# A change to a kernel

A Trainium2 kernel in raw Bass. Each change is traced through the code before it is run; then its result is given, and at the end why.

## The inputs

From the reference program:

~~~python
kernel_name = 'mk_flamingo_gated_d1_seqx_r8_f0e491'
~~~

The reference program's inputs, by name, type and shape:

~~~text
x: float32 [4, 256, 256]
ctx_512: float32 [4, 256, 64]
g_xattn: float32 [1]
g_ffn: float32 [1]
L0_xattn_q_norm_w: float32 [256]
L0_xattn_k_norm_w: float32 [64]
L0_xattn_w_out: float32 [256, 256]
L0_ffn_wq: float32 [256, 2048]
L0_ffn_bq: float32 [2048]
L0_ffn_wk: float32 [256, 2048]
L0_ffn_bk: float32 [2048]
L0_ffn_wv: float32 [256, 2048]
L0_ffn_bv: float32 [2048]
L0_ffn_wo: float32 [2048, 256]
L0_ffn_bo: float32 [256]
L0_ffn_ln1_w: float32 [256]
L0_ffn_ln1_b: float32 [256]
L0_ffn_ln2_w: float32 [256]
L0_ffn_ln2_b: float32 [256]
L0_ffn_w_gate: float32 [256, 4]
L0_ffn_we1: float32 [4, 256, 256]
L0_ffn_be1: float32 [4, 256]
L0_ffn_we2: float32 [4, 256, 256]
L0_ffn_be2: float32 [4, 256]
~~~

## The kernel

This version passes the check below. Parts that the changes do not touch are left out, as marked.

~~~python
from contextlib import ExitStack
import numpy as np
import concourse.bass as bass
from concourse import mybir
F32 = mybir.dt.float32
F32R = mybir.dt.float32r
BF16 = mybir.dt.bfloat16
I32 = mybir.dt.int32
ALU = mybir.AluOpType
ACT = mybir.ActivationFunctionType
AX = mybir.AxisListType
P = 128
B, S, D = 4, 256, 256
NT = B * S // P
KT = D // P
# ... lines 16 to 19 left out
H, HD = 16, 128
NP = H // 2
U = 2 * B
NU = NP * U
# ... lines 24 to 29 stand in the diff
C_ID, C_MASK, C_XCOS, C_XSIN, C_RCOSQ, C_RSINQ, C_RCOSK, C_RSINK, C_TIE = 0, 128, 384, 416, 448, 704, 960, 1216, 1472
C_END = 1488
# ... lines 32 to 38 stand in the diff
        def ps(name, shape=(P, 512), dt=F32):
            return stack.enter_context(nc.psum_tensor(name, list(shape), dt))
        def sem(name):
            return stack.enter_context(nc.semaphore(name))
        x_sb = sb("x_sb", [P, NT, D])
        ctx_sb = sb("ctx_sb", [P, NT, 64])
# ... lines 45 to 49 left out
        w_out_sb = sb("w_out_sb", [P, KT, D])
        w_gate_sb = sb("w_gate_sb", [P, KT, E])
        be2_sb = sb("be2_sb", [E, D])
        yacc = sb("yacc", [P, NT, D])
        hH = sb("hH", [P, KT, NT * P], F32R)
        hL = sb("hL", [P, KT, NT * P], F32R)
        mv = sb("mv", [P, NT, 2])
        bnst = sb("bnst", [P, NT, 6])
        small = sb("small", [P, 160])
# ... lines 59 to 66 left out
        woL = sb("woL", [P, 2, D], F32R)
# ... lines 68 to 71 left out
        QT = sb("QT", [P, 4, NT * P])
        V = sb("V", [P, NT, 256])
# ... lines 74 to 78 left out
        o_parts = sb("o_parts", [P, 2, 1024], F32R)
        oH = o_parts[:, 0, :].rearrange("p (m r n) -> p m r n", m=2, r=2)
# ... lines 81 to 86 stand in the diff
        we2L = weL[:, 2048:4096].rearrange("p (e n) -> p e n", e=NE)
        G = sb("G", [P, 2, 512])
# ... lines 89 to 91 left out
        combT = sb("combT", [E, NT, P])
        qn = sb("qn", [P, 2, D])
        kpack = V[:, :, :].rearrange("p t n -> p (t n)").bitcast(BF16).rearrange("p (n s d) -> p n s d", s=XS, d=XD)
        qpack = sb("qpack", [P, 2, 2, 8, XS, XD], BF16)
        kT = sb("kT", [P, B, XG, 256], BF16)
        qT = qk_room[:, :, :].rearrange("p a n -> p (a n)").bitcast(BF16).rearrange("p (x t h n) -> p x t h n", x=2, t=2, h=8)
# ... lines 98 to 106 stand in the diff
        rden = sb("rden", [P, 2, XH])
        WKC = sb("WKC", [P, 2, 64])
        WKS = sb("WKS", [P, 2, 64])
        kf = yacc[:, 0:2, :].rearrange("p t n -> p (t n)").rearrange("p (t n) -> p t n", t=NT)
        kf2 = yacc[:, 2:4, :].rearrange("p t n -> p (t n)").rearrange("p (t n) -> p t n", t=NT)
        kr = yacc[:, 4:6, :].rearrange("p t n -> p (t n)").rearrange("p (t n) -> p t n", t=NT)
        nh = sb("nh", [P, 2, D])
        hT = sm[:, :, :].rearrange("p a n -> p (a n)")[:, 0:512].rearrange("p (k n) -> p k n", k=KT)
        bank = [ps(f"bank{n}") for n in range(8)]
        S_B = bank[0:2]
        PT_B = bank[2:4]
        O_B = bank[4:6]
        M_B = bank[6:8]
        ident = cst_sb[:, C_ID:C_ID + P]
        ident_bf = bf_sb[:, 0:P]
        mask_bf = bf_sb[:, P:2 * P]
# ... lines 123 to 129 stand in the diff
        s = {n: sem(n) for n in names.split()}
        def wait(eng, name, value):
            eng.wait_ge(s[name], value)
        x_v = x.rearrange("b (t p) d -> p (b t) d", p=P)
        ctx_v = ctx_in.rearrange("b (t p) d -> p (b t) d", p=P)
# ... lines 135 to 138 left out
        M6, M7 = [("Q", 0, 0, 0), ("Q", 0, 0, 1)], [("K", b) for b in range(B)]
        for b in range(B):
            M6 += [("Q", b, 1, 0), ("Q", b, 1, 1)] + ([("OT", b - 1)] if b else [])
            M6 += [("Q", b + 1, 0, 0), ("Q", b + 1, 0, 1)] if b + 1 < B else []
            M7 += [("PJ", b), ("NT", b)]
        M6 += [("OT", B - 1)]
# ... lines 145 to 152 stand in the diff
                step(0, j)
            with eng.Fori(1, NP - peeled) as i:
                for j in range(U):
                    step(i, j)
            for i in range(NP - peeled, NP):
                for j in range(U):
                    step(i, j)
            for j in range(4):
                step(NP, j)
        def unit(i, j, lag):
            if not isinstance(i, int):
# ... lines 164 to 169 left out
        def pt_copy(eng, p):
            eng.wait_ge(s["pt_pe"], p + 1)
            if p >= 2:
                eng.wait_ge(s["pv_pe"], p - 1)
            copy = eng.tensor_copy if eng is nc.vector else eng.copy
            copy(PTs[:, p % 2, :], PT_B[p % 2][:, :]).then_inc(s[copier(p)[0]], 1)
        h2T = QT[:, 0:2, :]
        bank_bf = [bank[n][:, :].bitcast(BF16) for n in (6, 7)]
        block = stack.enter_context(nc.Block())
        @block.sync
        def _(sp):
            sp.dma_start(cst_sb[:, :], cst).then_inc(s["d_cst"], 16)
            sp.dma_start(ctx_sb[:, :, :], ctx_v).then_inc(s["d_ctx"], 16)
            sp.dma_start(rows_sb[:, :], rows.to_broadcast([P, R_END])).then_inc(s["d_rows"], 16)
            for b in range(B):
                sp.dma_start(x_sb[:, 2 * b:2 * b + 2, :], x_v[:, 2 * b:2 * b + 2, :]).then_inc(s[f"d_x{b}"], 16)
            sp.dma_start(cols_sb[:, :], cols).then_inc(s["d_cols"], 16)
# ... lines 187 to 197 stand in the diff
            sp.wait_ge(s["wo_ready"], 1)
            sp.dma_start(stgo[:, :, :], wo[1]).then_inc(s["d_wo"], 16)
            def swap(n, q):
                sp.wait_ge(s["chunk_f"], n + 1)
                sp.dma_start(qk_sw[0:64, q, :], qk_f[64:128, q, :]).then_inc(s[f"d_sw{q}"], 16)
                sp.dma_start(qk_sw[64:128, q, :], qk_f[0:64, q, :]).then_inc(s[f"d_sw{q}"], 16)
            for n in range(LEAD):
                swap(n, n % 2)
            def step(i, j):
                if unit(i, j, -LEAD):
                    swap(U * i + j + LEAD, j % 2)
            steps(sp, step)
            for b in range(B):
                sp.wait_ge(s["c_fin"], b + 1)
                sp.dma_start(out_v[:, 2 * b:2 * b + 2, :], yacc[:, 2 * b:2 * b + 2, :]).then_inc(s["d_out"], 16)
            sp.wait_ge(s["d_out"], 16 * B)
        @block.gpsimd
        def _(pool):
            seq = [0]
            def link(ins):
                seq[0] += 1
                ins.then_inc(s["pool_seq"], 1)
                pool.wait_ge(s["pool_seq"], seq[0])
# ... lines 221 to 242 left out
            def prep(b, X):
                if X == 0:
                    pool.wait_ge(s["qn_ready"], b + 1)
                if b:
                    pool.wait_ge(s["m6_pe"], m6["Q", b - 1, X, 1] + 1)
                qv = qn[:, :, X * P:(X + 1) * P]
                q4 = qv.rearrange("p t (h d) -> p t h d", d=XD)
                g4 = qf2[:, :].rearrange("p (t h d) -> p t h d", t=2, d=XD)
                w4 = WS[:, X, :, :].rearrange("p t (h d) -> p t h d", d=XD)
                pool.tensor_tensor(qf[:, :].rearrange("p (t n) -> p t n", t=2), qv, WC[:, X, :, :], ALU.mult)
                for t in range(2):
                    pool.tensor_tensor(g4[:, t, :, 0:8], q4[:, t, :, 8:16], w4[:, t, :, 0:8], ALU.mult)
                    last = pool.tensor_tensor(g4[:, t, :, 8:16], q4[:, t, :, 0:8], w4[:, t, :, 8:16], ALU.mult)
                link(last)
                link(pool.tensor_tensor(qf[:, :], qf[:, :], qf2[:, :], ALU.add))
                part = qpack[:, X, :, :, :, :].rearrange("p t h s d -> p (t h) s d")
                f = qf[:, :].rearrange("p (n d) -> p n d", d=XD)
                r = qr[:, :].rearrange("p (n d) -> p n d", d=XD)
                link(pool.tensor_copy(part[:, :, 0, :], f))
                link(pool.tensor_tensor(r, f, part[:, :, 0, :], ALU.subtract))
                link(pool.tensor_copy(part[:, :, 3, :], r))
                link(pool.tensor_tensor(r, r, part[:, :, 3, :], ALU.subtract))
                pool.tensor_copy(part[:, :, 6, :], r).then_inc(s["q_parts"], 1)
                pool.wait_ge(s["q_parts"], 2 * b + X + 1)
            def low_qk(c, p):
                r, k = divmod(c, 2)
                col = B_BQ + 16 * k + 2 * p + r
                pool.tensor_copy(qk_bias[:, c:c + 1], cols_sb[:, bass.ds(col, 1)]).then_inc(s["wqk_bias"], 1)
                pool.wait_ge(s["wqk_half"], 4 * p + c + 1)
                pool.tensor_tensor(wqkL[:, c], stg[:, k, :, r * HD:(r + 1) * HD], wqkH[:, c].bitcast(F32),
                                   ALU.subtract).then_inc(s["wqk_ready"], 1)
            def low_v(p):
                pool.wait_ge(s["wv_half"], p + 1)
                pool.tensor_tensor(wvL[:, :, :], stg[:, W_V, :, :], wvH[:, :, :].bitcast(F32), ALU.subtract).then_inc(s["wv_ready"], 1)
            def low_o(p):
                pool.wait_ge(s["wo_half"], p + 1)
                pool.tensor_tensor(woL[:, :, :], stgo[:, :, :], woH[:, :, :].bitcast(F32), ALU.subtract).then_inc(s["wo_ready"], 1)
            prep(0, 0)
            prep(0, 1)
            pool.wait_ge(s["d_ctx"], 16)
            for b in range(B):
# ... lines 284 to 289 stand in the diff
                r, k = divmod(c, 2)
                pool.tensor_copy(wqkH[:, c], stg[:, k, :, r * HD:(r + 1) * HD]).then_inc(s["wqk_half"], 1)
                low_qk(c, 0)
            pool.tensor_copy(wvH[:, :, :], stg[:, W_V, :, :]).then_inc(s["wv_half"], 1)
            low_v(0)
# ... lines 295 to 311 stand in the diff
                pool.wait_ge(s["hH_ready"], b + 1)
                cut = slice(256 * b, 256 * (b + 1))
                pool.tensor_tensor(hL[:, :, cut], hT[:, :, :], hH[:, :, cut].bitcast(F32), ALU.subtract).then_inc(s["h_ready"], 1)
            def rope_sin(sw_count, q, k):
                pool.wait_ge(s[f"d_sw{q}"], sw_count)
# ... lines 317 to 324 stand in the diff
                    rope_sin(32 * (4 * i + (j + LEAD) // 2 + 1), j % 2, j % 2)
                if more and j < 4:
                    low_qk(j, i + 1)
                if j == 3 and not (isinstance(i, int) and (i == 0 or i >= NP)):
# ... lines 329 to 334 stand in the diff
                cut = slice(256 * b, 256 * (b + 1))
                pool.tensor_tensor(hL[:, :, cut], h2T[:, :, cut], hH[:, :, cut].bitcast(F32), ALU.subtract).then_inc(s["c_h"], 1)
            for n in range(2 * NE):
                c, m = divmod(n, NE)
# ... lines 339 to 342 left out
                pool.tensor_copy(GH[:, (n // 2) % 2, n % 2, :], G[:, n % 2, :]).then_inc(s["c_gH"], 1)
        @block.scalar
        def _(act):
            act.wait_ge(s["d_ctx"], 16)
            for t in range(NT):
                ins = act.activation(kf2[:, t, :], ctx_sb[:, t, :], ACT.Square, accum_out=small[:, 8 + t:9 + t])
                ins.then_inc(s["ssk_done"], 1)
            act.wait_ge(s["d_rows"], 16)
            act.activation(small[:, 96:98], rows_sb[:, R_GX:R_GX + 2], ACT.Tanh).then_inc(s["tanh_done"], 1)
            def q_evac(b, X, t):
                n = m6["Q", b, X, t]
                act.wait_ge(s["m6_pe"], n + 1)
                act.activation(qT[:, X, t, :, :].rearrange("p h n -> p (h n)"), bank_bf[0][:, :], ACT.Copy).then_inc(s["m6_free"], 1)
            def o_evac(b):
                act.wait_ge(s["m6_pe"], m6["OT", b] + 1)
                act.activation(onT[:, :, :, :].rearrange("p k t n -> p (k t n)"), bank[6][:, :], ACT.Copy).then_inc(s["m6_free"], 1)
            def h_high(b):
                act.wait_ge(s["hT_ready"], b + 1)
                act.activation(hH[:, :, 256 * b:256 * (b + 1)], hT[:, :, :], ACT.Copy).then_inc(s["hH_ready"], 1)
            q_evac(0, 0, 0)
            q_evac(0, 0, 1)
            for p in range(NPX):
# ... lines 365 to 372 left out
                                         ACT.Exp, bias=nxm[:, p % 2, n:n + 1])
# ... lines 374 to 390 stand in the diff
                    act.wait_ge(s["rope_done"], n - 1)
# ... lines 392 to 397 stand in the diff
                q = j % 2
                more = not (isinstance(i, int) and i >= NP - 1)
# ... lines 400 to 408 left out
                if unit(i, j, -LEAD):
# ... lines 410 to 412 left out
                if unit(i, j, 1):
# ... lines 414 to 416 left out
                    act.activation(PTs[:, 1 - q, 0:384], bank[2][:, 0:384], ACT.Copy).then_inc(s["b_ptcopy"], 1)
                if unit(i, j, 2):
# ... lines 419 to 421 left out
                    act.activation(oH[:, ((j - 2) // 2) % 2, q, :], bank[3][:, 0:256], ACT.Copy).then_inc(s["b_oH"], 1)
                if more and j < 4:
# ... lines 424 to 426 left out
                    act.activation(wqkH[:, j], stg[:, k, :, r * HD:(r + 1) * HD], ACT.Copy).then_inc(s["wqk_half"], 1)
                if j == 3 and not (isinstance(i, int) and (i == 0 or i >= NP)):
                    act.wait_ge(s["d_wo"], 16 * (i + 1))
                    act.wait_ge(s["b_wo"], 4 * i)
                    act.activation(woH[:, :, :], stgo[:, :, :], ACT.Copy).then_inc(s["wo_half"], 1)
# ... lines 432 to 440 stand in the diff
                    act.dma_start(stg[:, :, :, :], wqkv[bass.ds(i + 2, 1)].rearrange("a p w k n -> (a p) w k n")).then_inc(s["d_wqkv"], 16)
            steps(act, step, 2)
            for b in range(B):
                act.wait_ge(s["c_hT"], b + 1)
                act.activation(hH[:, :, 256 * b:256 * (b + 1)], h2T[:, :, 256 * b:256 * (b + 1)], ACT.Copy).then_inc(s["c_hH"], 1)
# ... lines 446 to 449 left out
            for n in range(2 * NE):
                c, m = divmod(n, NE)
# ... lines 452 to 454 left out
                act.activation(G[:, n % 2, :], bank[n % 2][:, :], ACT.Gelu,
                               bias=cols_sb[:, B_BE1 + m:B_BE1 + m + 1]).then_inc(s["c_gelu"], 1)
        @block.vector
        def _(dve):
            seq = [0]
            def link(ins):
# ... lines 461 to 480 stand in the diff
            for t in range(NT):
                if t % 2 == 0:
                    dve.wait_ge(s[f"d_x{t // 2}"], 16)
                ins = dve.bn_stats(bnst[:, t, :], x_sb[:, t, :])
            link(ins)
            for t in range(NT):
                ins = dve.bn_aggr(mv[:, t, :], bnst[:, t, :])
            link(ins)
# ... lines 489 to 508 stand in the diff
                ins = dve.tensor_scalar(kr[:, t, :], ctx_sb[:, t, :], small[:, 40 + t:41 + t], XD ** -0.5, ALU.mult, ALU.mult)
# ... lines 510 to 519 left out
            link(dve.tensor_tensor(kf[:, :, :], kf[:, :, :], kf2[:, :, :], ALU.add))
# ... lines 521 to 539 left out
            for b in range(B):
                dve.wait_ge(s["m7_pe"], m7["K", b] + 1)
                dve.tensor_copy(kT[:, b, :, :].rearrange("p g n -> p (g n)"), bank_bf[1][:, :]).then_inc(s["m7_free"], 1)
            def norm_out(b):
# ... lines 544 to 548 left out
                for t in range(2):
                    o = O_B[t][:, 0:XH * VW].rearrange("p (h d) -> p h d", d=VW)
# ... lines 551 to 581 stand in the diff
                                            cols_sb[:, bias + k:bias + k + 1], ALU.mult, ALU.add)
                return ins
            def hidden_t(b):
                dve.wait_ge(s["m7_pe"], m7["NT", b] + 1)
                if b == 0:
                    dve.wait_ge(s["d_cols"], 16)
                else:
                    dve.wait_ge(s["h_ready"], b)
# ... lines 590 to 596 stand in the diff
                dve.wait_ge(s["s_pe"], p + 1)
                if p >= 2:
# ... lines 599 to 621 stand in the diff
                dve.tensor_tensor(QT[:, c, cols_].rearrange("p (b t) -> p b t", b=2), qk_f[:, q, :].rearrange("p (b t) -> p b t", b=2),
                                  cst_sb[:, col:col + 256].unsqueeze(1).to_broadcast([P, 2, 256]), ALU.mult).then_inc(s["chunk_cos"], 1)
            def rope_add(n, q, c, cols_):
                dve.wait_ge(s["chunk_sw"], n + 1)
                dve.wait_ge(s["chunk_cos"], n + 1)
                dve.tensor_tensor(QT[:, c, cols_], QT[:, c, cols_], qk_sw[:, q, :], ALU.add).then_inc(s["rope_done"], 1)
            def v_out(m, b, p):
                dve.wait_ge(s["v_pe"], m + 1)
# ... lines 630 to 643 stand in the diff
                q = j % 2
                if unit(i, j, 0):
# ... lines 646 to 648 left out
                    dve.memset(small[:, 111:112], 0.0)
                    dve.tensor_tensor_reduce(sm[:, q, 0:P], S_B[q][:, 0:P], cst_sb[:, C_MASK + P:C_MASK + 256], 1.0, 3e38,
                                             ALU.add, ALU.min, nm[:, q, 0:1])
                    dve.tensor_tensor_reduce(sm[:, q, P:3 * P], S_B[q][:, P:3 * P], cst_sb[:, C_MASK:C_MASK + 256], 1.0, 3e38,
                                             ALU.add, ALU.min, nm[:, q, 1:2]).then_inc(s["b_max"], 1)
                if unit(i, j, -4):
                    rope_add(T + 4, q, j % 4, groups[(j + 4) // 4 % 2])
# ... lines 656 to 658 left out
                if j % 2 == 1 and unit(i, j, 5):
# ... lines 660 to 663 left out
                    dve.tensor_tensor(y, y, bank[7][:, :], ALU.add).then_inc(s["b_yadd"], 1)
# ... lines 665 to 673 left out
                if unit(i, j, 2):
                    dve.wait_ge(s["b_oH"], T - 1)
                    h = oH[:, ((j - 2) // 2) % 2, q, :]
                    dve.tensor_tensor(oL[:, ((j - 2) // 2) % 2, q, :], bank[3][:, 0:256], h.bitcast(F32), ALU.subtract).then_inc(s["b_oL"], 1)
# ... lines 678 to 701 left out
            dve.tensor_tensor(V3(32), V3(0), Gt(96, 8).unsqueeze(2).to_broadcast([P, NT, E]), ALU.subtract).then_inc(s["c_gmax"], 1)
# ... lines 703 to 724 left out
            dve.tensor_tensor(Gt(392, 8), Gt(384, 8), Gt(376, 8), ALU.subtract).then_inc(s["c_gdiff"], 1)
# ... lines 726 to 731 left out
            dve.tensor_tensor(Gt(0, 32), Gt(120, 32), Gt(152, 32), ALU.add).then_inc(s["c_comb"], 1)
            dve.wait_ge(s["c_combT_pe"], 1)
            dve.tensor_copy(combT[:, 0:4, :].rearrange("p t n -> p (t n)"), bank[2][0:E, :])
            dve.tensor_copy(combT[:, 4:8, :].rearrange("p t n -> p (t n)"), bank[3][0:E, :]).then_inc(s["c_combT"], 1)
            for b in range(B):
                dve.wait_ge(s["c_be"], b + 1)
                y = yacc[:, 2 * b:2 * b + 2, :].rearrange("p t n -> p (t n)")
                dve.tensor_tensor(y, y, bank[6 + b % 2][:, :], ALU.add).then_inc(s["c_init"], 1)
            dve.wait_ge(s["c_init"], B)
            def low(n):
                dve.wait_ge(s["c_gH"], n + 1)
                dve.tensor_tensor(GL[:, (n // 2) % 2, n % 2, :], G[:, n % 2, :], GH[:, (n // 2) % 2, n % 2, :].bitcast(F32),
                                  ALU.subtract).then_inc(s["c_gL"], 1)
            def accumulate(m):
# ... lines 746 to 755 left out
                if e == E - 1:
                    dve.wait_ge(s["c_acc"], 2 * m + 2)
                    for b in range(2 * c, 2 * c + 2):
                        y = yacc[:, 2 * b:2 * b + 2, :].rearrange("p t n -> p (t n)")
                        xb = x_sb[:, 2 * b:2 * b + 2, :].rearrange("p t n -> p (t n)")
                        dve.scalar_tensor_tensor(y, y, small[:, 97:98], xb, ALU.mult, ALU.add).then_inc(s["c_fin"], 1)
# ... lines 762 to 767 left out
        def _(pe):
# ... lines 769 to 771 left out
            for b in range(B):
                if b:
                    pe.wait_ge(s["m7_free"], b)
# ... lines 775 to 778 left out
                ins.then_inc(s["m7_pe"], 1)
            def q_turn(b, X, t):
                n = m6["Q", b, X, t]
                pe.wait_ge(s["qpack_ready"], 2 * b + X + 1)
                if n:
                    pe.wait_ge(s["m6_free"], n)
# ... lines 785 to 787 left out
            def out_turn(b):
                n = m6["OT", b]
                pe.wait_ge(s["on_ready"], b + 1)
                pe.wait_ge(s["m6_free"], n)
                for k in range(KT):
                    for t in range(2):
                        ins = pe.transpose(bank[6][:, (2 * k + t) * P:(2 * k + t + 1) * P], on[:, t, k * P:(k + 1) * P], ident)
                ins.then_inc(s["m6_pe"], 1)
            def out_project(b):
                n = m7["PJ", b]
                pe.wait_ge(s["m6_free"], m6["OT", b] + 1)
                pe.wait_ge(s["m7_free"], n)
                if b == 0:
                    pe.wait_ge(s["d_wout"], 16)
                for t in range(2):
                    for k in range(KT):
                        ins = pe.matmul(bank[7][:, 256 * t:256 * (t + 1)], onT[:, k, t, :], w_out_sb[:, k, :], start=(k == 0), stop=(k == 1))
                ins.then_inc(s["m7_pe"], 1)
            def norm_turn(b):
                n = m7["NT", b]
                pe.wait_ge(s["nh_ready"], b + 1)
                pe.wait_ge(s["m7_free"], n)
                for k in range(KT):
                    for t in range(2):
                        ins = pe.transpose(bank[7][:, (2 * k + t) * P:(2 * k + t + 1) * P], nh[:, t, k * P:(k + 1) * P], ident)
                ins.then_inc(s["m7_pe"], 1)
            def x_scores(p):
# ... lines 815 to 817 left out
                pe.wait_ge(s["m6_free"], m6["Q", b, k // 6, 1] + 1)
                if p == 0:
                    pe.wait_ge(s["m7_free"], B)
# ... lines 821 to 826 left out
            def x_turn(p):
                pe.wait_ge(s["s_exp"], p + 1)
                if p >= 2:
                    pe.wait_ge(s[copier(p - 2)[0]], copier(p - 2)[1])
                for n in range(4):
                    ins = pe.transpose(PT_B[p % 2][:, n * P:(n + 1) * P], PR[:, p % 2, n * P:(n + 1) * P], ident)
                ins.then_inc(s["pt_pe"], 1)
            def x_values(p):
                b, k = divmod(p, XP)
                g, t, heads = piece(k)
                pe.wait_ge(s[copier(p)[0]], copier(p)[1])
                if p == 0:
                    pe.wait_ge(s["va_ready"], 1 + B)
                if k == 0 and b:
                    pe.wait_ge(s["on_ready"], b)
                for n, h in enumerate(heads):
                    for kt in range(t + 1):
                        ins = pe.matmul(O_B[t][:, h * VW:(h + 1) * VW], PTs[:, p % 2, (n * (t + 1) + kt) * P:(n * (t + 1) + kt + 1) * P],
                                        vA[:, 2 * b + kt, g, :], start=(kt == 0), stop=(kt == t))
# ... lines 846 to 872 stand in the diff
                for (aH, aL), (bH, bL) in pairs:
# ... lines 874 to 877 left out
            def project_qk(n, q, c, g, guard):
                if guard:
                    pe.wait_ge(s["chunk_f"], n - 1)
                cut = slice(512 * g, 512 * (g + 1))
                three(O_B[q][:, :], [((wqkH[:, c, k, :], wqkL[:, c, k, :]), (hH[:, k, cut], hL[:, k, cut])) for k in range(KT)]).then_inc(s["chunk_pe"], 1)
            def project_v(m, b, guard):
                if guard:
                    pe.wait_ge(s["v_ready"], m)
                for t in range(2):
# ... lines 887 to 902 stand in the diff
                if unit(i, j, 0):
# ... lines 904 to 907 left out
                    kt_ = QT[:, 2 * r + 1, 256 * b:256 * (b + 1)]
                    pe.matmul(S_B[q][:, 0:P], QT[:, 2 * r, 256 * b:256 * b + P], kt_[:, 0:P], start=True, stop=True)
                    pe.matmul(S_B[q][:, P:3 * P], QT[:, 2 * r, 256 * b + P:256 * (b + 1)], kt_, start=True, stop=True).then_inc(s["b_s"], 1)
                if unit(i, j, -LEAD):
                    if 2 <= j < 6:
                        pe.wait_ge(s["wqk_ready"], 4 * (i + 1) + j - 2 + 1)
                    c, g = chunk_at(j)
                    project_qk(T + LEAD, q, c, g, True)
# ... lines 916 to 922 left out
                if unit(i, j, 2):
# ... lines 924 to 930 left out
                    pe.matmul(bank[3][:, P:256], V[:, 2 * b + 1, r * HD:(r + 1) * HD], PTs[:, q, 256:384], start=False, stop=True).then_inc(s["b_pv"], 1)
                if v_event(i, j):
                    m = (j + 3) // 2
                    pe.wait_ge(s["wv_ready"], i + m // B + 1)
# ... lines 935 to 960 left out
            def middle(n):
# ... lines 962 to 966 left out
                cut = slice(512 * c, 512 * (c + 1))
                three(bank[n % 2][:, :], [((we1H[:, k, m * P:(m + 1) * P], we1L[:, k, m * P:(m + 1) * P]), (hH[:, k, cut], hL[:, k, cut])) for k in range(KT)]).then_inc(s["c_mid"], 1)
            def expert_out(m):
                c, e = divmod(m, E)
                pe.wait_ge(s["c_gL"], 2 * m + 2)
                for hf in range(2):
                    if m:
                        pe.wait_ge(s["c_acc"], 2 * (m - 1) + hf + 1)
                    for t in range(2):
                        cut = slice((2 * hf + t) * P, (2 * hf + t + 1) * P)
# ... lines 977 to 982 stand in the diff
            for n in range(NT):
                ins = pe.transpose(bank[2 + n // 4][0:E, (n % 4) * P:(n % 4 + 1) * P], gate[:, E * n:E * (n + 1)], ident)
            ins.then_inc(s["c_combT_pe"], 1)
            pe.wait_ge(s["c_combT"], 1)
            for b in range(B):
                if b >= 2:
                    pe.wait_ge(s["c_init"], b - 1)
                for t in range(2):
                    ins = pe.matmul(bank[6 + b % 2][:, 256 * t:256 * (t + 1)], combT[:, 2 * b + t, :], be2_sb[:, :], start=True, stop=True)
                ins.then_inc(s["c_be"], 1)
            pe.wait_ge(s["c_init"], B)
            for n in range(2, 2 * NE):
# ... lines 995 to 1021 left out
def kernel(**inputs):
# ... lines 1023 to 1026 left out
    def kxn(m, n):
        return m.reshape(n, P, *m.shape[1:]).swapaxes(0, 1)
    def col(v):
        return v.reshape(-1, P).T
    def pairs(m):
        return m.reshape(KT, P, NP, 256).transpose(2, 1, 0, 3)
    c = constants()
    arrays = {
        "x": a["x"],
        "ctx": a["ctx_512"],
        "cst": c,
        "cols": np.concatenate([col(w["bq"]), col(w["bk"]), col(w["ln1_w"]), col(w["ln1_b"]), col(w["ln2_w"]),
                                col(w["ln2_b"]), col(w["be1"])], 1),
        "rows": np.concatenate([a["L0_xattn_q_norm_w"], a["L0_xattn_k_norm_w"], w["bo"], a["g_xattn"], a["g_ffn"]])[None],
        "bv": w["bv"][None],
        "wqkv": np.stack([pairs(w["wq"]), pairs(w["wk"]), pairs(w["wv"])], 2),
        "wo": w["wo"].reshape(NP, 2, P, D).swapaxes(1, 2),
# ... lines 1044 to 1051 stand in the diff
    for name, v in arrays.items():
        args.append(nc.dram_tensor(name, v.shape, mybir.dt.from_np(v.dtype), kind="ExternalInput").ap())
    args.append(nc.dram_tensor("out_y", (B, S, D), F32, kind="ExternalOutput").ap())
    build_kernel(nc, *args)
    r = run_bass_kernel_spmd(nc, [arrays], core_ids=[0])
    return r.results[0]["out_y"]
~~~

## The check

Each version is built for the chip and then run in the instruction-level simulator with its race detector on. The run must end, and the outputs must be finite and agree with the reference within bounds. A version can fail by a data race, a semaphore race, a deadlock, NaN or inf, wrong values, a read of memory that it has not written, or a refusal by the build. The simulator fills memory that was never written with NaN and refuses most reads of bytes that still belong to an earlier tile.

## Change 1, to the kernel above

~~~diff
--- before.py
+++ after.py
@@ -24,6 +24,7 @@
 LEAD = 6
 E, I, IT = 4, 256, 2
 NE = E * IT
+WE_CUT = (KT * E * I + NE * D) // NP
 BIG = 1e30
 EPS = 1e-5
 RSQRT_SEED = 1597463007.0
@@ -32,7 +33,7 @@
 B_BQ, B_BK, B_L1W, B_L1B, B_L2W, B_L2B, B_BE1, B_END = 0, 16, 32, 34, 36, 38, 40, 48
 R_QW, R_KW, R_BO, R_GX, R_GF, R_END = 0, 256, 320, 576, 577, 578
 W_Q, W_K, W_V = 0, 1, 2
-def build_kernel(nc, x, ctx_in, cst, cols, rows, bv, wqkv, wo, w_out_t, w_gate, be2, we1, we2, out):
+def build_kernel(nc, x, ctx_in, cst, cols, rows, bv, wqkv, wo, w_out_t, w_gate, be2, we, out):
     with ExitStack() as stack:
         def sb(name, shape, dt=F32):
             return stack.enter_context(nc.sbuf_tensor(name, shape, dt))
@@ -81,6 +82,7 @@
         oL = o_parts[:, 1, :].rearrange("p (m r n) -> p m r n", m=2, r=2)
         weH = sb("weH", [P, 4096], F32R)
         weL = sb("weL", [P, 4096], F32R)
+        stge = sb("stge", [P, WE_CUT])
         we1H = weH[:, 0:2048].rearrange("p (k n) -> p k n", k=KT)
         we1L = weL[:, 0:2048].rearrange("p (k n) -> p k n", k=KT)
         we2H = weH[:, 2048:4096].rearrange("p (e n) -> p e n", e=NE)
@@ -98,9 +100,7 @@
         vA = sb("vA", [P, NT, XG, VW])
         WC = sb("WC", [P, 2, 2, P])
         WS = sb("WS", [P, 2, 2, P])
-        qf = sb("qf", [P, 256])
-        qf2 = sb("qf2", [P, 256])
-        qr = sb("qr", [P, 256])
+        qf, qf2, qr = G[:, 0, 0:256], G[:, 0, 256:512], G[:, 1, 0:256]
         on = sb("on", [P, 2, D])
         onT = sb("onT", [P, KT, 2, P])
         nxm = sb("nxm", [P, 2, 4])
@@ -123,7 +123,7 @@
         names = """d_x0 d_x1 d_x2 d_x3 d_ctx d_cst d_cols d_rows d_bv d_wout d_small d_wqkv d_wo d_we d_sw0 d_sw1 d_out
         bf_ready dve_seq pool_seq ssk_done wtab_ready va_ready qn_ready q_parts qpack_ready kpack_ready
         m6_pe m7_pe m6_free m7_free s_pe s_max s_exp pt_pe pt_copy_act pt_copy_dve pv_pe on_ready tanh_done
-        nh_ready yacc_init hT_ready hH_ready h_ready we_ready
+        nh_ready yacc_init hT_ready hH_ready h_ready we_half we_ready
         wqk_ready wqk_half wqk_bias wv_ready wv_half wo_ready wo_half b_recip c_gmax c_gexp c_gdiff chunk_pe chunk_f chunk_cos chunk_sw rope_done
         b_s b_max b_exp b_norm b_pt b_ptcopy b_pv b_oH b_oL b_wo b_yadd v_pe v_ready
         c_nh c_tr c_hT c_hH c_h c_logit c_comb c_combT_pe c_combT c_be c_init c_mid c_gelu c_gH c_gL c_exp_pe c_acc c_fin"""
@@ -145,8 +145,10 @@
         m6 = {e: n for n, e in enumerate(M6)}
         m7 = {e: n for n, e in enumerate(M7)}
         NPX = XP * B
+        def copied_by_act(p):
+            return p % 3 != 0
         def copier(p):
-            by_act = [n % 3 == 2 for n in range(p + 1)]
+            by_act = [copied_by_act(n) for n in range(p + 1)]
             return ("pt_copy_act", sum(by_act)) if by_act[p] else ("pt_copy_dve", p + 1 - sum(by_act))
         def steps(eng, step, peeled=1):
             for j in range(U):
@@ -187,11 +189,10 @@
             sp.dma_start(stg[:, :, :, :], wqkv[0]).then_inc(s["d_wqkv"], 16)
             sp.dma_start(stgo[:, :, :], wo[0]).then_inc(s["d_wo"], 16)
             sp.dma_start(w_out_sb[:, :, :], w_out_t).then_inc(s["d_wout"], 16)
+            sp.dma_start(stge[:, :], we[0]).then_inc(s["d_we"], 16)
             sp.dma_start(w_gate_sb[:, :, :], w_gate).then_inc(s["d_small"], 16)
             sp.dma_start(be2_sb[:, :], be2).then_inc(s["d_small"], 16)
             sp.dma_start(bv_sb[:, :], bv.to_broadcast([P, H * HD])).then_inc(s["d_bv"], 16)
-            sp.dma_start(QT[:, 0:2, :].rearrange("p c n -> p (c n)"), we1).then_inc(s["d_we"], 16)
-            sp.dma_start(QT[:, 2:4, :].rearrange("p c n -> p (c n)"), we2).then_inc(s["d_we"], 16)
             sp.wait_ge(s["wv_ready"], 1)
             sp.wait_ge(s["wqk_ready"], 4)
             sp.dma_start(stg[:, :, :, :], wqkv[1]).then_inc(s["d_wqkv"], 16)
@@ -284,6 +285,10 @@
                 pool.tensor_copy(vA[:, 2 * b:2 * b + 2, :, 0:XD].rearrange("p t g d -> p (t g) d"), ctx_sb[:, 2 * b:2 * b + 2, :].rearrange("p t (g d) -> p (t g) d", d=XD)).then_inc(s["va_ready"], 1)
             prep(1, 0)
             prep(1, 1)
+            prep(2, 0)
+            prep(2, 1)
+            prep(3, 0)
+            prep(3, 1)
             pool.wait_ge(s["d_wqkv"], 16)
             pool.wait_ge(s["d_cols"], 16)
             for c in range(4):
@@ -295,17 +300,7 @@
             pool.wait_ge(s["d_wo"], 16)
             pool.tensor_copy(woH[:, :, :], stgo[:, :, :]).then_inc(s["wo_half"], 1)
             low_o(0)
-            prep(2, 0)
-            prep(2, 1)
-            pool.wait_ge(s["d_we"], 32)
-            qt_flat = QT[:, :, :].rearrange("p c n -> p (c n)")
-            for a in range(0, 4096, 1024):
-                link(pool.tensor_copy(weH[:, a:a + 1024], qt_flat[:, a:a + 1024]))
-                pool.tensor_tensor(weL[:, a:a + 1024], qt_flat[:, a:a + 1024],
-                                   weH[:, a:a + 1024].bitcast(F32), ALU.subtract).then_inc(s["we_ready"], 1)
-            prep(3, 0)
-            prep(3, 1)
-            for b in range(B):
+            def hidden_low(b):
                 pool.wait_ge(s["nh_ready"], b + 1)
                 y = yacc[:, 2 * b:2 * b + 2, :]
                 pool.tensor_tensor(y, y, rows_sb[:, R_BO:R_BO + D].unsqueeze(1).to_broadcast([P, 2, D]), ALU.add).then_inc(s["yacc_init"], 1)
@@ -317,8 +312,12 @@
                 col = C_RSINK if k else C_RSINQ
                 v = qk_sw[:, q, :].rearrange("p (b t) -> p b t", b=2)
                 pool.tensor_tensor(v, v, cst_sb[:, col:col + 256].unsqueeze(1).to_broadcast([P, 2, 256]), ALU.mult).then_inc(s["chunk_sw"], 1)
+            for b in range(B - 1):
+                hidden_low(b)
             for n in range(LEAD):
                 rope_sin(32 * (n // 2 + 1), n % 2, n % 2)
+                if n == 2:
+                    hidden_low(B - 1)
             def step(i, j):
                 more = not (isinstance(i, int) and i >= NP - 1)
                 if unit(i, j, -LEAD):
@@ -329,6 +328,10 @@
                     low_o(i)
                 if more and j == 4:
                     low_v(i + 1)
+                if j == 7 and not (isinstance(i, int) and i >= NP):
+                    pool.wait_ge(s["we_half"], i + 1)
+                    cut = bass.ds(WE_CUT * i, WE_CUT)
+                    pool.tensor_tensor(weL[:, cut], stge[:, :], weH[:, cut].bitcast(F32), ALU.subtract).then_inc(s["we_ready"], 1)
             steps(pool, step)
             for b in range(B):
                 pool.wait_ge(s["c_hH"], b + 1)
@@ -374,17 +377,19 @@
                 ins.then_inc(s["s_exp"], 1)
                 if k in (1, 2):
                     q_evac(b, 1, k - 1)
-                if k == 3 and b:
+                if k == 4 and b:
                     o_evac(b - 1)
                 if k in (7, 9) and b + 1 < B:
                     q_evac(b + 1, 0, (k - 7) // 2)
-                if k == 9 and b:
-                    h_high(b - 1)
-                if p >= 1 and (p - 1) % 3 == 2:
-                    pt_copy(act, p - 1)
-            pt_copy(act, NPX - 1)
+                if k == 2 and b >= 2:
+                    h_high(b - 2)
+                if p >= 2 and copied_by_act(p - 2):
+                    pt_copy(act, p - 2)
+            for p in range(NPX - 2, NPX):
+                if copied_by_act(p):
+                    pt_copy(act, p)
+            h_high(B - 2)
             o_evac(B - 1)
-            h_high(B - 1)
             def chunk_out(n, q, c, guard):
                 act.wait_ge(s["chunk_pe"], n + 1)
                 if guard:
@@ -392,6 +397,8 @@
                 act.activation(qk_f[:, q, :], O_B[q][:, :], ACT.Identity, bias=qk_bias[:, c:c + 1]).then_inc(s["chunk_f"], 1)
             act.wait_ge(s["wqk_bias"], 4)
             for n in range(LEAD):
+                if n == 3:
+                    h_high(B - 1)
                 chunk_out(n, n % 2, n % 4, n >= 2)
             def step(i, j):
                 T = U * i + j
@@ -432,9 +439,15 @@
                 if more and j == 4:
                     act.wait_ge(s["v_pe"], 4 * i + 4)
                     act.activation(wvH[:, :, :], stg[:, W_V, :, :], ACT.Copy).then_inc(s["wv_half"], 1)
+                if j == 0 and not (isinstance(i, int) and (i == 0 or i >= NP)):
+                    act.wait_ge(s["we_ready"], i)
+                    act.dma_start(stge[:, :], we[bass.ds(i, 1)].rearrange("a p n -> (a p) n")).then_inc(s["d_we"], 16)
                 if j == 5 and not (isinstance(i, int) and (i == 0 or i >= NP - 1)):
                     act.wait_ge(s["wo_ready"], i + 1)
                     act.dma_start(stgo[:, :, :], wo[bass.ds(i + 1, 1)].rearrange("a p w n -> (a p) w n")).then_inc(s["d_wo"], 16)
+                if j == 6 and not (isinstance(i, int) and i >= NP):
+                    act.wait_ge(s["d_we"], 16 * (i + 1))
+                    act.activation(weH[:, bass.ds(WE_CUT * i, WE_CUT)], stge[:, :], ACT.Copy).then_inc(s["we_half"], 1)
                 if j == 6 and not (isinstance(i, int) and i >= NP - 2):
                     act.wait_ge(s["wqk_ready"], 4 * (i + 2))
                     act.wait_ge(s["wv_ready"], i + 2)
@@ -461,20 +474,17 @@
                 seq[0] += 1
                 ins.then_inc(s["dve_seq"], 1)
                 dve.wait_ge(s["dve_seq"], seq[0])
-            def rsqrt(v, y, t):
+            def rsqrt_seed(v, y, t):
                 link(dve.tensor_scalar(t.bitcast(I32), v.bitcast(I32), 1, None, ALU.logical_shift_right))
                 link(dve.tensor_scalar(y.bitcast(I32), t.bitcast(I32), -1.0, RSQRT_SEED, ALU.mult, ALU.add))
+            def rsqrt_step(v, y, t):
+                link(dve.scalar_tensor_tensor(t, y, -0.5, y, ALU.mult, ALU.mult))
+                link(dve.tensor_tensor(t, t, v, ALU.mult))
+                link(dve.scalar_tensor_tensor(y, t, 1.5, y, ALU.add, ALU.mult))
+            def rsqrt(v, y, t):
+                rsqrt_seed(v, y, t)
                 for _ in range(3):
-                    link(dve.scalar_tensor_tensor(t, y, -0.5, y, ALU.mult, ALU.mult))
-                    link(dve.tensor_tensor(t, t, v, ALU.mult))
-                    link(dve.scalar_tensor_tensor(y, t, 1.5, y, ALU.add, ALU.mult))
-            def two_norms(var, n, r1, r2, a, t):
-                link(dve.tensor_scalar(a, var, EPS, None, ALU.add))
-                rsqrt(a, r1, t)
-                link(dve.tensor_tensor(a, var, r1, ALU.mult))
-                link(dve.tensor_tensor(a, a, r1, ALU.mult))
-                link(dve.tensor_scalar(a, a, EPS, None, ALU.add))
-                rsqrt(a, r2, t)
+                    rsqrt_step(v, y, t)
             dve.wait_ge(s["d_cst"], 16)
             dve.tensor_copy(ident_bf, ident)
             dve.tensor_scalar(mask_bf, cst_sb[:, C_MASK + P:C_MASK + 2 * P], -1.0, None, ALU.mult).then_inc(s["bf_ready"], 1)
@@ -489,20 +499,15 @@
             SM = lambda a, n: small[:, a:a + n]
             dve.wait_ge(s["ssk_done"], NT)
             link(dve.tensor_copy(SM(0, 8), mv[:, :, 1]))
-            link(dve.tensor_scalar(SM(8, 8), SM(8, 8), 1.0 / 64, None, ALU.mult))
-            link(dve.tensor_scalar(SM(16, 16), SM(0, 16), EPS, None, ALU.add))
+            dve.tensor_scalar(SM(16, 8), SM(0, 8), 1.0 + EPS, EPS * EPS, ALU.mult, ALU.add)
+            link(dve.tensor_scalar(SM(24, 8), SM(8, 8), 1.0 / 64, EPS, ALU.mult, ALU.add))
             rsqrt(SM(16, 16), SM(32, 16), SM(48, 16))
-            link(dve.tensor_tensor(SM(16, 8), SM(0, 8), SM(32, 8), ALU.mult))
-            link(dve.tensor_tensor(SM(16, 8), SM(16, 8), SM(32, 8), ALU.mult))
-            link(dve.tensor_scalar(SM(16, 8), SM(16, 8), EPS, None, ALU.add))
-            rsqrt(SM(16, 8), SM(64, 8), SM(48, 8))
-            link(dve.tensor_tensor(SM(72, 8), SM(32, 8), SM(64, 8), ALU.mult))
             def norm_q(b):
                 if b:
                     dve.wait_ge(s["q_parts"], 2 * b)
                 for t in range(2):
                     n = 2 * b + t
-                    ins = dve.tensor_scalar(qn[:, t, :], x_sb[:, n, :], mv[:, n, 0:1], small[:, 72 + n:73 + n], ALU.subtract, ALU.mult)
+                    ins = dve.tensor_scalar(qn[:, t, :], x_sb[:, n, :], mv[:, n, 0:1], small[:, 32 + n:33 + n], ALU.subtract, ALU.mult)
                 ins.then_inc(s["qn_ready"], 1)
             norm_q(0)
             for t in range(NT):
@@ -551,31 +556,39 @@
                     ins = dve.tensor_tensor(on[:, t, :].rearrange("p (h d) -> p h d", d=XD), o[:, :, 0:XD],
                                             rden[:, t, :].unsqueeze(2).to_broadcast([P, XH, XD]), ALU.mult)
                 ins.then_inc(s["on_ready"], 1)
-            def residual(b):
-                dve.wait_ge(s["m7_pe"], m7["PJ", b] + 1)
-                dve.wait_ge(s["tanh_done"], 1)
+            def residual(b, phase):
+                v, y, w = SM(112, 4), SM(116, 4), SM(120, 4)
                 xb = x_sb[:, 2 * b:2 * b + 2, :]
-                ins = dve.scalar_tensor_tensor(xb.rearrange("p t n -> p (t n)"), bank[7][:, :], small[:, 96:97],
-                                               xb.rearrange("p t n -> p (t n)"), ALU.mult, ALU.add)
-                ins.then_inc(s["m7_free"], 1)
-                dve.wait_ge(s["m7_free"], m7["PJ", b] + 1)
-                for t in range(2):
-                    ins = dve.bn_stats(bnst[:, t, :], x_sb[:, 2 * b + t, :])
-                link(ins)
-                for t in range(2):
-                    ins = dve.bn_aggr(mv[:, 2 * b + t, :], bnst[:, t, :])
-                link(ins)
-                link(dve.tensor_copy(SM(100, 2), mv[:, 2 * b:2 * b + 2, 1]))
-                two_norms(SM(100, 2), 2, SM(102, 2), SM(104, 2), SM(106, 2), SM(108, 2))
-                for t in range(2):
-                    n = 2 * b + t
-                    ins = dve.tensor_scalar(yacc[:, n, :], x_sb[:, n, :], mv[:, n, 0:1], small[:, 102 + t:103 + t], ALU.subtract, ALU.mult)
-                link(ins)
-                if b:
-                    dve.wait_ge(s["m7_pe"], m7["NT", b - 1] + 1)
-                for t in range(2):
-                    ins = dve.tensor_scalar(nh[:, t, :], yacc[:, 2 * b + t, :], small[:, 104 + t:105 + t], None, ALU.mult)
-                ins.then_inc(s["nh_ready"], 1)
+                if phase == 0:
+                    dve.wait_ge(s["m7_pe"], m7["PJ", b] + 1)
+                    dve.wait_ge(s["tanh_done"], 1)
+                    ins = dve.scalar_tensor_tensor(xb.rearrange("p t n -> p (t n)"), bank[7][:, :], small[:, 96:97],
+                                                   xb.rearrange("p t n -> p (t n)"), ALU.mult, ALU.add)
+                    ins.then_inc(s["m7_free"], 1)
+                if phase == 1:
+                    dve.wait_ge(s["m7_free"], m7["PJ", b] + 1)
+                    for t in range(2):
+                        ins = dve.bn_stats(bnst[:, t, :], x_sb[:, 2 * b + t, :])
+                    link(ins)
+                    for t in range(2):
+                        ins = dve.bn_aggr(mv[:, 2 * b + t, :], bnst[:, t, :])
+                    link(ins)
+                if phase == 2:
+                    dve.tensor_scalar(v[:, 0:2], mv[:, 2 * b:2 * b + 2, 1], EPS, None, ALU.add)
+                    link(dve.tensor_scalar(v[:, 2:4], mv[:, 2 * b:2 * b + 2, 1], 1.0 + EPS, EPS * EPS, ALU.mult, ALU.add))
+                    rsqrt_seed(v, y, w)
+                if 3 <= phase <= 5:
+                    rsqrt_step(v, y, w)
+                if phase == 5:
+                    for t in range(2):
+                        n = 2 * b + t
+                        ins = dve.tensor_scalar(yacc[:, n, :], x_sb[:, n, :], mv[:, n, 0:1], y[:, t:t + 1], ALU.subtract, ALU.mult)
+                    if b:
+                        dve.wait_ge(s["m7_pe"], m7["NT", b - 1] + 1)
+                    for t in range(2):
+                        n = 2 * b + t
+                        ins = dve.tensor_scalar(nh[:, t, :], x_sb[:, n, :], mv[:, n, 0:1], y[:, 2 + t:3 + t], ALU.subtract, ALU.mult)
+                    ins.then_inc(s["nh_ready"], 1)
             def affine(b, dst, bank_n, w, bias):
                 for k in range(KT):
                     ins = dve.tensor_scalar(dst[:, k, :], bank[bank_n][:, 256 * k:256 * (k + 1)], cols_sb[:, w + k:w + k + 1],
@@ -590,7 +603,7 @@
                 ins = affine(b, hT, 7, B_L1W, B_L1B)
                 ins.then_inc(s["m7_free"], 1)
                 dve.wait_ge(s["m7_free"], m7["NT", b] + 1)
-                dve.tensor_copy(small[:, 110:111], small[:, 109:110]).then_inc(s["hT_ready"], 1)
+                dve.memset(small[:, 110:111], 0.0).then_inc(s["hT_ready"], 1)
             for p in range(NPX):
                 b, k = divmod(p, XP)
                 g, t, heads = piece(k)
@@ -599,23 +612,25 @@
                     dve.wait_ge(s["s_exp"], p - 1)
                 dve.tensor_reduce(nxm[:, p % 2, 0:len(heads)], S_B[p % 2][:, :].rearrange("p (h n) -> p h n", h=len(heads)),
                                   AX.X, ALU.max, negate=True).then_inc(s["s_max"], 1)
-                if p >= 1 and (p - 1) % 3 != 2:
-                    pt_copy(dve, p - 1)
+                if p >= 2 and not copied_by_act(p - 2):
+                    pt_copy(dve, p - 2)
                 if k == 0 and b + 1 < B:
                     norm_q(b + 1)
-                if k == 2 and b:
+                if k == 1 and b >= 2:
+                    hidden_t(b - 2)
+                if k == 3 and b:
                     norm_out(b - 1)
-                if k == 4 and b + 1 < B:
+                if k == 5 and b + 1 < B:
                     pack(b + 1, 0)
-                if k == 6 and b:
-                    residual(b - 1)
-                if k == 8 and b + 1 < B:
+                if k >= 6 and b:
+                    residual(b - 1, k - 6)
+                if k == 10 and b + 1 < B:
                     pack(b + 1, 1)
-                if k == 9 and b:
-                    hidden_t(b - 1)
+            for p in range(NPX - 2, NPX):
+                if not copied_by_act(p):
+                    pt_copy(dve, p)
+            hidden_t(B - 2)
             norm_out(B - 1)
-            residual(B - 1)
-            hidden_t(B - 1)
             def rope_cos(n, q, c, cols_):
                 dve.wait_ge(s["chunk_f"], n + 1)
                 col = C_RCOSK if c % 2 else C_RCOSQ
@@ -630,14 +645,26 @@
                 bias = bv_sb[:, bass.ds(256 * p, 256)].unsqueeze(1).to_broadcast([P, 2, 256])
                 dve.tensor_tensor(V[:, 2 * b:2 * b + 2, :], bank[6][:, :].rearrange("p (t n) -> p t n", t=2), bias, ALU.add).then_inc(s["v_ready"], 1)
             groups = (slice(0, 512), slice(512, 1024))
-            dve.wait_ge(s["we_ready"], 4)
             dve.wait_ge(s["d_bv"], 16)
-            for n in range(LEAD):
-                rope_cos(n, n % 2, n % 4, groups[n // 4])
-                if n < 2:
-                    v_out(n, n, 0)
-                if 1 <= n <= 4:
-                    rope_add(n - 1, (n - 1) % 2, n - 1, groups[0])
+            residual(B - 1, 0)
+            residual(B - 1, 1)
+            rope_cos(0, 0, 0, groups[0])
+            residual(B - 1, 2)
+            rope_cos(1, 1, 1, groups[0])
+            rope_add(0, 0, 0, groups[0])
+            for phase in (3, 4, 5):
+                residual(B - 1, phase)
+            rope_add(1, 1, 1, groups[0])
+            v_out(0, 0, 0)
+            rope_cos(2, 0, 2, groups[0])
+            hidden_t(B - 1)
+            rope_add(2, 0, 2, groups[0])
+            rope_cos(3, 1, 3, groups[0])
+            v_out(1, 1, 0)
+            rope_add(3, 1, 3, groups[0])
+            for n in range(4, LEAD):
+                rope_cos(n, n % 2, n % 4, groups[1])
+            dve.wait_ge(s["h_ready"], B)
             dve.wait_ge(s["yacc_init"], B)
             def step(i, j):
                 T = U * i + j
@@ -846,27 +873,24 @@
                 ins.then_inc(s["pv_pe"], 1)
             q_turn(0, 0, 0)
             q_turn(0, 0, 1)
-            for p in range(NPX + 2):
+            for p in range(NPX + 3):
                 b, k = divmod(p, XP)
+                if k == 0 and b >= 2:
+                    norm_turn(b - 2)
                 if p < NPX:
                     x_scores(p)
                     if k in (1, 2):
                         q_turn(b, 1, k - 1)
-                    if k == 3 and b:
+                    if k == 4 and b:
                         out_turn(b - 1)
-                    if k == 5 and b:
+                    if k == 6 and b:
                         out_project(b - 1)
-                    if k == 9 and b:
-                        norm_turn(b - 1)
                     if k in (7, 9) and b + 1 < B:
                         q_turn(b + 1, 0, (k - 7) // 2)
-                if 1 <= p <= NPX:
-                    x_turn(p - 1)
-                if p >= 2:
-                    x_values(p - 2)
-            out_turn(B - 1)
-            out_project(B - 1)
-            norm_turn(B - 1)
+                if 2 <= p < NPX + 2:
+                    x_turn(p - 2)
+                if p >= 3:
+                    x_values(p - 3)
             def three(outp, pairs):
                 n = 3 * len(pairs)
                 m = 0
@@ -887,16 +911,23 @@
                     cut = slice((2 * b + t) * P, (2 * b + t + 1) * P)
                     ins = three(bank[6][:, 256 * t:256 * (t + 1)], [((hH[:, k, cut], hL[:, k, cut]), (wvH[:, k, :], wvL[:, k, :])) for k in range(KT)])
                 ins.then_inc(s["v_pe"], 1)
+            out_turn(B - 1)
+            pe.wait_ge(s["h_ready"], 2)
+            pe.wait_ge(s["wqk_ready"], 4)
+            project_qk(0, 0, 0, 0, False)
+            project_qk(1, 1, 1, 0, False)
+            out_project(B - 1)
+            pe.wait_ge(s["wv_ready"], 1)
+            pe.wait_ge(s["m6_free"], len(M6))
+            project_v(0, 0, False)
+            project_qk(2, 0, 2, 0, True)
+            norm_turn(B - 1)
+            project_v(1, 1, True)
+            project_qk(3, 1, 3, 0, True)
+            pe.wait_ge(s["m7_free"], len(M7))
             pe.wait_ge(s["h_ready"], B)
-            pe.wait_ge(s["m7_free"], len(M7))
-            pe.wait_ge(s["m6_free"], len(M6))
-            pe.wait_ge(s["on_ready"], B)
-            pe.wait_ge(s["wv_ready"], 1)
-            pe.wait_ge(s["wqk_ready"], 4)
-            for n in range(LEAD):
-                project_qk(n, n % 2, n % 4, n // 4, n >= 2)
-                if n < 2:
-                    project_v(n, n, n >= 1)
+            for n in range(4, LEAD):
+                project_qk(n, n % 2, n % 4, 1, True)
             def step(i, j):
                 T = U * i + j
                 q = j % 2
@@ -977,6 +1008,7 @@
                         ins = three(bank[6 + hf][:, 256 * t:256 * (t + 1)],
                                     [((GH[:, m % 2, k, cut], GL[:, m % 2, k, cut]), (we2H[:, 2 * e + k, :], we2L[:, 2 * e + k, :])) for k in range(IT)])
                     ins.then_inc(s["c_exp_pe"], 1)
+            pe.wait_ge(s["we_ready"], NP)
             middle(0)
             middle(1)
             pe.wait_ge(s["c_comb"], 1)
@@ -1044,8 +1076,8 @@
         "w_out_t": kxn(a["L0_xattn_w_out"].T, KT),
         "w_gate": kxn(w["w_gate"], KT),
         "be2": w["be2"],
-        "we1": kxn(w["we1"].transpose(1, 0, 2).reshape(D, E * I), KT).reshape(P, -1),
-        "we2": kxn(w["we2"].reshape(E * I, D), NE).reshape(P, -1),
+        "we": np.concatenate([kxn(w["we1"].transpose(1, 0, 2).reshape(D, E * I), KT).reshape(P, -1),
+                              kxn(w["we2"].reshape(E * I, D), NE).reshape(P, -1)], 1).reshape(P, NP, WE_CUT).swapaxes(0, 1),
     }
     nc = bacc.Bacc("TRN2", target_bir_lowering=False, num_devices=1)
     args, arrays = [], {f"in_{k}": np.ascontiguousarray(v) for k, v in arrays.items()}
~~~

### Trace

1. Hunks in order.
- `WE_CUT` is added. Two expert-weight inputs become one `we`, and a new SBUF buffer `stge` is added.
- `qf, qf2, qr` become slices of `G`.
- Semaphore `we_half` is added. `copied_by_act(p)` is `p % 3 != 0`.
- SP loads `stge` once, and the two loads into `QT` go.
- Pool: the `prep` calls of batches 2 and 3 move up, the bulk expert split goes, `hidden_low(b)` is a function, and `weL` pieces are made at j=7.
- Act: the schedule of `o_evac`, `h_high` and `pt_copy` shifts. `stge` loads at j=0, and `weH` pieces are made at j=6.
- DVE: the rsqrt is split, the double norm is fused, `residual` has phases, and the tail is interleaved.
- PE: transposes lag by two and values by three, `norm_turn` is later, and the tail is interleaved with projections. `we_ready` is awaited before `middle(0)`.

2. Sizes. `WE_CUT = (2*4*256 + 8*256)//8 = 512`, and 8 pieces fill the 4096 columns. SBUF gains 2048 bytes and loses 3072 per partition. The host array `[P,4096]` becomes `[8,P,512]`, so piece i matches columns 512i onward. Argument order `be2, we, out` agrees with the dict.

3. `G` as scratch. `G[:, 0, 0:256]` is a [P,256] view, and the three slices are disjoint. The last pool read ends in `q_parts`. Act writes `G` only in the Gelu stage, long after the chain through `pack`, Q turns and attention. No overlap.

4. Fused norm. r1·r2 = 1/sqrt((v+e)(v/(v+e)+e)) = 1/sqrt(v(1+e)+e²), which is what `1.0 + EPS, EPS * EPS` gives. `norm_q` now reads `small[:, 32+n]`, the first 8 results. Keys still read 40+t, fed by `SM(24,8)`. In `residual`, `y[0:2]` is r1 for `yacc` and `y[2:4]` is the product for `nh`. The unlinked first `tensor_scalar` of each pair precedes a linked one on the same strict FIFO engine, whose link waits before any reader.

5. Does XP give the phases 0..5? With 16 heads, t=0 takes 4 pieces of four heads and t=1 takes 8 of two, so XP=12 and NPX=48. Phase k-6 runs 0..5, so phase 5 occurs at k=11.

6. Lagged pipeline, middle trip p=20. PE does `x_scores(20)`, `x_turn(18)`, `x_values(17)`.
- `x_turn(18)` needs copy 16, made by act at its trip 18 (16%3=1).
- `x_values(17)` needs copy 17, made by act at trip 19.
- `pt_copy(18)` on DVE at trip 20 needs `pt_pe>=19`, from this PE trip, and `pv_pe>=17`, from `x_values(16)` at trip 19.
- Exp's own guard for `PR` is left out. A two-slot guard of `pt_pe>=p-1` asks for `x_turn(18)`, which needs exp 18 and copy 16.

Last trips: PE reaches p=50 with `x_values(47)`. Pieces 46 and 47 both belong to act and its tail loop copies them. `copier` uses the same predicate, so counts agree.

7. Batch boundary. The last value of batch b-1 is issued at k=2. `norm_out(b-1)` at DVE k=3 follows it, and `x_values(12b)` at PE k=3 waits `on_ready>=b`. DVE k=3 needs only `x_scores` of that trip, issued first, so no cycle forms. `out_turn` at k=4, `o_evac` at k=4 and `out_project` at k=6 keep the M6 order (Q1, Q1, OT, next Q0, Q0).

8. M7 order is K0-3, PJ0, NT0, PJ1, and so on. PE issues PJ0 at b=1,k=6, NT0 at p=24, PJ1 at p=30, NT1 at p=36, PJ2 at p=42 and NT2 at p=48. PJ1 waits `m7_free>=6`, met by `hidden_t(0)` at DVE b=2,k=1. At p=48 `norm_turn(2)` waits `nh_ready>=3`, from DVE trip 47. That trip needs `x_turn(45)`, issued at PE trip 47. No cycle.

9. Can the moved preps starve `hidden_t(1)`, which waits `h_ready>=1` at b=3,k=1? Pool needs `qn_ready>=4` (b=2,k=0) and Q(2,1,1) on PE (b=2,k=2). Then come local weight splits and `hidden_low(0)`, needing `hH_ready>=1` from act at b=2,k=2. That in turn needs `hidden_t(0)` at k=1. All precede b=3. `norm_q(3)` waits `q_parts>=6`, given by `prep(2,1)`, also free by then.

10. `hT` is one buffer. `hidden_t(b)` waits `h_ready>=b`, after both act's read (through `hH_ready`) and pool's. The later `sm` use is behind `dve.wait_ge(s["h_ready"], B)`.

11. Tail hazards. `project_qk(0)` overwrites bank 4, which `norm_out(3)` reads; the explicit `on_ready` wait was removed. `out_turn(B - 1)` ahead of it waits `on_ready>=4`, which covers it. Projections 0-3 read columns 0:512, covered by `h_ready>=2`. `project_v(0)` in bank 6 waits `m6_free>=len(M6)`. `out_project(3)` in bank 7 waits `m7_free>=10`, after `hidden_t(2)`. Columns 512:1024 wait for `h_ready>=4`. `V` holds `kpack`, whose K turns were finished at the start. `QT` no longer stages weights, so dropping `we_ready>=4` exposes no printed reader.

12. Tail deadlock.
- PE: qk0, qk1, PJ3. Act: chunk_out 0, 1. DVE: residual 0,1, cos0, phase 2, cos1, add0.
- `add0` needs `chunk_sw>=1`. Pool must finish `hidden_low(2)`, needing `hH_ready>=3`; act's `h_high(2)` precedes its chunks and needs `hidden_t(2)`, which precedes `norm_out(3)`. Met.
- Phases 3-5 give `nh_ready=4`. qk2 needs `chunk_f>=1`; chunk_out 2 needs `rope_done>=1`. cos2 follows, then `hidden_t(3)` needs NT3, issued after qk2, and `h_ready>=3`. Met.
- Act `h_high(3)` sits before chunk 3. Pool does `hidden_low(3)` after sin2, and sin2 needs chunk 2 only.
- qk3 needs `v_ready>=1` and `chunk_f>=2`, both earlier. chunk_out 3 needs add1. cos3, v_out 1 and add3 follow. qk4 and qk5 need `chunk_f` 3 and 4; chunk_out 4 and 5 need adds 2 and 3.

Every wait is met by an earlier item.

13. Streamed expert weights. i=0: SP's load gives `d_we=16`, act at j=6 gives `we_half=1`, pool at j=7 gives `we_ready=1`. i=1: act at j=0 waits `we_ready>=1`, reloads, and `d_we=32` is met at j=6. i=7: `we_ready>=7`, `d_we>=128`, final `we_ready=8`. Step NP has only j<4, and its j=0 is excluded by the guard. One DMA on `d_we` is in flight at a time, so partial counts cannot mix, as the Trainium skill's "DMA: Bandwidth & Descriptors" requires. Act waiting for pool's j=7 finds pool needing only earlier act and SP work. PE reads after `pe.wait_ge(s["we_ready"], NP)`, which covers act's `weH` writes through `we_half`.

14. Operand legality. Pool touches only SBUF (`stge`, `weH`, `weL`), so the PSUM ban is untouched. Register-offset slices resemble `bv_sb[:, bass.ds(256 * p, 256)]`, but with `bitcast`; the slice is 512 contiguous elements inside the row, so no bound is crossed. The memset of `small[:,110]` follows the `m7_free` wait and signals after it.

15. Weighing. No printed access is left unordered and no cycle is found. The riskiest new access is `project_qk(0)` writing bank 4 after the wait removal, closed by `pe.wait_ge(s["on_ready"], b + 1)` in `out_turn`. Residual risk lies in left-out guards for exp and scores. The forecast is a pass.

Verdict before the run: it passes the check (chance of passing: 87 in 100).

### Result

The version passed the check.

## Why change 1 passed

A near version deadlocked:

~~~text
DeadlockException: Deadlock detected!
simulate(): machine quiescent with 18 timeline(s) still parked — deadlock:
  core 0 I-2132: parked on SemWait { wait: SyncWait { sync_type: semaphore, id: 161, ant_name: Some("chunk_sw"), wait_mode: sem_ge_imm, wait_value: Some(1), wait_reg: None }, receive_overhead_ns: 11 }
  core 0 I-399: parked on SemWait { wait: SyncWait { sync_type: semaphore, id: 140, ant_name: Some("nh_ready"), wait_mode: sem_ge_imm, wait_value: Some(4), wait_reg: None }, receive_overhead_ns: 35 }
[cut]
~~~

From that version to this one:

~~~diff
--- before.py
+++ after.py
@@ -301,5 +301,5 @@
             pool.tensor_copy(woH[:, :, :], stgo[:, :, :]).then_inc(s["wo_half"], 1)
             low_o(0)
-            for b in range(B):
+            def hidden_low(b):
                 pool.wait_ge(s["nh_ready"], b + 1)
                 y = yacc[:, 2 * b:2 * b + 2, :]
@@ -313,6 +313,10 @@
                 v = qk_sw[:, q, :].rearrange("p (b t) -> p b t", b=2)
                 pool.tensor_tensor(v, v, cst_sb[:, col:col + 256].unsqueeze(1).to_broadcast([P, 2, 256]), ALU.mult).then_inc(s["chunk_sw"], 1)
+            for b in range(B - 1):
+                hidden_low(b)
             for n in range(LEAD):
                 rope_sin(32 * (n // 2 + 1), n % 2, n % 2)
+                if n == 2:
+                    hidden_low(B - 1)
             def step(i, j):
                 more = not (isinstance(i, int) and i >= NP - 1)
@@ -394,5 +398,5 @@
             act.wait_ge(s["wqk_bias"], 4)
             for n in range(LEAD):
-                if n == 4:
+                if n == 3:
                     h_high(B - 1)
                 chunk_out(n, n % 2, n % 4, n >= 2)
~~~

The easiest place to break is the tail, where the last `residual` is interleaved with the first rope chunks. DVE issues `rope_add(0, 0, 0, groups[0])`, which waits for `chunk_sw` 1, before phases 3 to 5 of `residual(B - 1, ...)`, and only phase 5 raises `nh_ready` to 4. Pool supplies `chunk_sw` in `rope_sin`, and consumes `nh_ready` 4 in `hidden_low(B - 1)`.

The near version ran all four hidden blocks before any `rope_sin`. Its message shows both sides: I-2132 parked on `chunk_sw` 1 and I-399 on `nh_ready` 4. By the code the first is the DVE wait in `rope_add(0, ...)`. `nh_ready` 4 is awaited by Pool in `hidden_low(B - 1)` and also by PE in `norm_turn(B - 1)`, and the message does not name the engine. The cycle runs through Pool's wait: each increment lies behind the other wait.

Here `for b in range(B - 1):` runs only three blocks first, needing `nh_ready` 3, and `if n == 2:` places `hidden_low(B - 1)` after the third sine. So sine 0 frees add 0, phases 3 to 5 follow it, sine 1 frees add 1 after them, and the last block can run before sine 3. The rule is from the code and the message: queues issue in order, so a wait must not precede, on its own queue, the increment that its supplier needs. The Act move from `n == 4` to `n == 3` closes no printed cycle: `chunk_out(3, ...)` needs `rope_done` 2, from add 1. Keeping `n == 4` with the new Pool order was not run.

The trace in hindsight. The forecast was right. Step 12 decided it: it placed `hidden_low(2)` before add 0, phases 3-5 after it, and "Pool does `hidden_low(3)` after sin2". Its counts recompute: chunk 3 needs add 1, chunks 4 and 5 need adds 2 and 3. Step 15 ranked the bank 4 write as riskiest; that access is closed by `out_turn`, but the near run shows the tighter spot was the Pool and DVE crossing of step 12. Step 5 inferred the piece counts, since `XP` and `piece` are left out, and step 6 guessed the guard for `PR`; the pass shows no fault there in the simulator and settles nothing about the chip.

To carry over. When a serial stage is split and interleaved with the next across several queues, list each queue's waits and increments in order and check that no queue waits for a late block before giving the increment that block's producer needs first.
